# A change to a kernel

A Trainium2 kernel in raw Bass. Each change is traced through the code before it is run; then its result is given, and at the end why.

## The inputs

The reference program's inputs, by name, type and shape:

~~~text
L0_attn_x: float32 [2, 1024, 128]
L0_attn_in_proj_w: float32 [512, 128]
L0_attn_conv_w: float32 [256, 1, 4]
L0_attn_conv_b: float32 [256]
L0_attn_x_proj_w: float32 [96, 256]
L0_attn_dt_proj_w: float32 [256, 64]
L0_attn_dt_proj_b: float32 [256]
L0_attn_A_log: float32 [256, 16]
L0_attn_Dp: float32 [256]
L0_attn_out_proj_w: float32 [128, 256]
L0_ffn_weight: float32 [128, 128]
L0_ffn_bias: float32 [128]
L1_attn_A_log: float32 [16]
L1_attn_B: float32 [16, 128]
L1_attn_C: float32 [128, 16]
L1_attn_D: float32 [128]
L1_attn_W_delta: float32 [128, 128]
L1_attn_b_delta: float32 [128]
L1_ffn_Wr: float32 [128, 8]
L1_ffn_norm_w: float32 [8, 128]
L1_ffn_Wg: float32 [8, 128, 256]
L1_ffn_Wu: float32 [8, 128, 256]
L1_ffn_Wd: float32 [8, 256, 128]
L1_ffn_f_norm: float32 [128]
L1_ffn_fWg: float32 [128, 64]
L1_ffn_fWu: float32 [128, 64]
L1_ffn_fWd: float32 [64, 128]
~~~

## The kernel

This version passes the check below. Parts that the changes do not touch are left out, as marked.

~~~python
from contextlib import ExitStack
import concourse.bass as bass
from concourse import mybir
F32 = mybir.dt.float32
F32R = mybir.dt.float32r
F16 = mybir.dt.float16
BF16 = mybir.dt.bfloat16
F8 = mybir.dt.float8e4
U32 = mybir.dt.uint32
ALU = mybir.AluOpType
ACT = mybir.ActivationFunctionType
AX = mybir.AxisListType
P = 128
BATCH, LENGTH = 2, 1024
TOKENS = BATCH * LENGTH
CHUNK = 512
BLOCKS = CHUNK // P
CHUNKS = TOKENS // CHUNK
PER_BATCH = LENGTH // CHUNK
HALVES = 2
INNER = HALVES * P
STATE = 16
RANK = 64
TAPS = 4
EXPERTS = 8
HIDDEN = 256
SIDE = 64
CAPACITY = 512
LN_EPS = 1e-5
RMS_EPS = 1e-6
RING = 4
STEPS = CHUNKS * STATE
LEAD = 2
GROUP = 3
NETS = EXPERTS + 1
EXP_LN = "natural_log_exp_and_others"
PARAMS = {
    "ident": P, "conv_w": HALVES * TAPS, "conv_b": HALVES, "dt_b": HALVES, "a_log": HALVES * STATE,
    "skip": HALVES, "in_x": HALVES * P, "in_res": INNER, "x_proj": HALVES * 96, "dt_proj": INNER,
    "out_proj": HALVES * P, "ffn_w": P, "ffn_b": P, "l1_b": STATE, "l1_c": P, "l1_d": 1, "l1_delta": P,
    "l1_delta_b": 1, "l1_a_log": 1, "router": EXPERTS, "norm_w": EXPERTS, "f_norm": 1,
    "side_g": SIDE, "side_u": SIDE, "side_d": P, "before": P, "index": EXPERTS,
}
AT, _n = {}, 0
for _k, _w in PARAMS.items():
    AT[_k] = (_n, _w)
    _n += _w
PARAM_COLS = _n
FIRST_COLS = AT["out_proj"][0]
STEP = tuple(range(STATE))
_PRE = tuple(at - STATE for at in (1.5, 1.5, 2, 2, 3, 4, 4, 4))
_TAIL = tuple(at + STATE for at in (1, 2, 2.5, 2.6, 3.5, 4, 4.1, 5.5, 6, 6.5, 7, 7, 7.5, 7.6, 8, 8.5))
_GATE = tuple(STATE + at for at in (8, 10.5, 13) for e in range(GROUP))
_UP = tuple(STATE + at + e * 0.5 + 0.5 for at in (8, 10.5, 13) for e in range(GROUP))
def _later(places, by):
    return tuple(at + by for at in places)
PLACES = {
    "sync": {"pre": _PRE, "step": STEP, "fin": (33,)},
    "tensor": {"pre": _PRE, "skip": (1,), "finish": _later(STEP, 1.5), "tail": _TAIL, "gate": _GATE, "up": _UP,
               "down": _later(_UP, 1)},
    "scalar": {"pre": _PRE, "step": _later(STEP, -LEAD), "tail": _TAIL, "gate": _GATE, "fin": (32.5, 33)},
    "gpsimd": {"du": (-8,), "step": _later(STEP, -LEAD), "tail": _TAIL},
    "vector": {"delta": (-10.5,), "step": STEP, "finish": _later(STEP, 1.5), "tail": _TAIL, "join": _later(_UP, 0.5),
               "accum": _later(_UP, 1.5), "fin": (32.5, 33)},
}
class Marks:
    def __init__(self, sem, names):
        self.sem, self.names = sem, names.split()
        assert len(set(self.names)) == len(self.names)
    def done(self, c, name):
        return c * len(self.names) + self.names.index(name) + 1
def build(nc, x_t, params, w_gate, w_up, w_down, bc_dram, out):
    with ExitStack() as ctx:
        def sb(name, shape, dt=F32):
            return ctx.enter_context(nc.sbuf_tensor(name, shape, dt))
        def bank(name):
            return ctx.enter_context(nc.psum_tensor(name, [P, 512], F32))
        def sem(name):
            return ctx.enter_context(nc.semaphore(name))
        par = sb("par", [P, PARAM_COLS])
        def par_of(name):
            a, w = AT[name]
            return par[:, a:a + w]
        ident = par_of("ident")
        conv_w, conv_b, dt_b = par_of("conv_w"), par_of("conv_b"), par_of("dt_b")
        skip = par_of("skip")
        in_x = par_of("in_x").rearrange("p (h m) -> p h m", h=HALVES)
        in_res = par_of("in_res")
# ... lines 89 to 103 left out
        before = sb("before", [P, P], BF16)
# ... lines 105 to 110 left out
        sp_relu = sb("sp_relu", [P, HALVES, CHUNK])
        acc = sb("acc", [P, BLOCKS, P])
        x1 = sb("x1", [P, BLOCKS, P])
        hn = x1
        conv_diag = sp_relu[:, :, :].rearrange("p h (k d) -> p h k d", k=TAPS)
        ffn_t, ffn_t2, ffn_t3, ffn_big = (acc[:, i, :] for i in range(4))
        w_loaded = {"wg": gelu[:, 0:2, :, :].rearrange("p r f (e n) -> p (r f e) n", n=HIDDEN),
                    "wu": hidden[:, :, :, :].rearrange("p r f (e n) -> p (r f e) n", n=HIDDEN)}
        l1_ln = l1_abs = gelu[:, 0, 0, :]
        l1_exp = gelu[:, 0, 1, :]
        l1_relu = gelu[:, 1, 0, :]
        l1_sp = l1_t = gelu[:, 1, 1, :]
        l1_step, l1_decay = gelu[0:STATE, 2, 0, :], gelu[0:STATE, 2, 1, :]
        l1_drive = hidden[0:STATE, 1, 0, :]
        u = sb("u", [P, HALVES, CHUNK])
        res_gate = sb("res_gate", [P, 2, HALVES, CHUNK])
        low = sb("low", [RANK + 2 * STATE, 2, CHUNK])
        sp_abs = sb("sp_abs", [P, HALVES, CHUNK])
        sp_exp = sb("sp_exp", [P, HALVES, CHUNK])
        sp_ln = sp_abs
        delta = sb("delta", [P, 2, HALVES, CHUNK])
        du = sb("du", [P, 2, HALVES, CHUNK])
        b_row = sb("b_row", [P, 2, 2, CHUNK])
        c_row = sb("c_row", [P, 2, 2, CHUNK])
        decay = sb("decay", [P, RING, HALVES, CHUNK])
        drive = sb("drive", [P, RING, HALVES, CHUNK])
        state, product = drive, decay
        carry = sb("carry", [P, HALVES, STATE])
        stats = sb("stats", [P, BLOCKS, 6])
        moments = sb("moments", [P, BLOCKS, 2])
        var_log = sb("var_log", [P, BLOCKS])
        rstd = sb("rstd", [P, BLOCKS])
        shift = sb("shift", [P, BLOCKS])
        x1_bias = sb("x1_bias", [P, BLOCKS, P])
        x1_q = sb("x1_q", [P, CHUNK], F8)
        ffn_out = sb("ffn_out", [P, BLOCKS, P], F16)
        r2 = x2 = x1_bias
        x2_t = sb("x2_t", [P, CHUNK])
        l1_state = sb("l1_state", [STATE, 2, CHUNK])
        mean_sq = sb("mean_sq", [P, BLOCKS])
        rms = sb("rms", [P, BLOCKS])
        rms_inv = sb("rms_inv", [P, BLOCKS])
        scale3 = sb("scale3", [P, BLOCKS])
# ... lines 154 to 186 left out
        ps_pre = bank("ps_pre")
        ps_y = [bank("ps_y0"), bank("ps_y1")]
        ps_g = [bank("ps_g0"), bank("ps_g1")]
        ps_u = [bank("ps_u0"), bank("ps_u1")]
# ... lines 191 to 196 left out
        loaded_down = sem("loaded_down")
        stored = sem("stored")
        pool_const = sem("pool_const")
        setup_dve = Marks(sem("setup_dve"), "diag zero skip_diag rate ones clip small_a clip_half half_a "
                          "big small mask diff mix cast before l1_diag side_g side_u")
        setup_act = Marks(sem("setup_act"), "a_exp l1_exp conv0 conv1")
        setup_pe = Marks(sem("setup_pe"), "conv0 conv1")
        split_dve = sem("split_dve")
        pre_pe = Marks(sem("pre_pe"), "conv0 conv1 res0 res1 low dt0 dt1")
        skip_pe = sem("skip_pe")
        pre_act = Marks(sem("pre_act"), "u0 u1 gate0 gate1 low abs0 relu0 abs1 relu1 exp0 exp1 ln0 ln1")
        pre_dve = Marks(sem("pre_dve"), "t0 a0 b0 t1 a1 b1 delta0 delta1")
        du_pool = sem("du_pool")
        rows_out = sem("rows_out")
        b_in = [sem(f"b_in{i}") for i in range(2)]
        c_in = [sem(f"c_in{i}") for i in range(2)]
        decay_act = sem("decay_act")
        drive_pool = sem("drive_pool")
        state_dve = sem("state_dve")
        carry_dve = sem("carry_dve")
        product_dve = sem("product_dve")
        y_pe = sem("y_pe")
        tail_pe = Marks(sem("tail_pe"), "r1 x1t ffn x2t dlt bx mean r3 hnt logits counts")
        tail_act = Marks(sem("tail_act"), "l1 rstd1 x1 x1q ffn l2 rstd2 x2 x2t abs exp ln relu step decay "
                         "l3 rstd3 l4 rms hn hnt hi x3 exps acc")
        tail_dve = Marks(sem("tail_dve"), "yg0 yg1 st1 mo1 sh1 r2 st2 mo2 sh2 t a b sp drive scan st3 mo3 vr msq sh3 inv s3 "
                         "f3 lo lg top cen tot tinv probs sort where wf p1 p2 picked late over kept w0 w wsum xw red psum pbef")
        tail_pool = Marks(sem("tail_pool"), "bias")
        gate_pe = sem("gate_pe")
        gelu_act = sem("gelu_act")
        up_pe = sem("up_pe")
        hidden_dve = sem("hidden_dve")
        down_pe = sem("down_pe")
        acc_dve = sem("acc_dve")
        fin_act = Marks(sem("fin_act"), "l rstd result")
        fin_dve = Marks(sem("fin_dve"), "st mo sh")
        def after(eng, marks, c, name):
            eng.wait_ge(marks.sem, marks.done(c, name))
        def tokens(c):
            return c // PER_BATCH, c % PER_BATCH * CHUNK
        def block_of(ap, j):
            return ap[:, j * P:(j + 1) * P]
        def blocks_of(ap):
            return ap.rearrange("p (j d) -> p j d", j=BLOCKS)
        def run(engine, **parts):
            order = sorted((STATE * c + at, c, i, k) for i, kind in enumerate(parts) for c in range(CHUNKS)
                           for k, at in enumerate(PLACES[engine][kind]))
            kinds = list(parts.values())
            for _, c, i, k in order:
                kinds[i](c, k)
        block = ctx.enter_context(nc.Block())
        @block.sync
        def _(sp):
            sp.dma_start(par[:, 0:FIRST_COLS], params[:, 0:FIRST_COLS]).then_inc(loaded_first, 16)
            for c in range(CHUNKS):
                b, t0 = tokens(c)
                sp.dma_start(x_in[:, b, TAPS - 1 + t0:TAPS - 1 + t0 + CHUNK],
                             x_t[:, c * CHUNK:(c + 1) * CHUNK]).then_inc(loaded_x[c], 16)
                if c == 0:
                    sp.dma_start(par[:, FIRST_COLS:], params[:, FIRST_COLS:]).then_inc(loaded_rest, 16)
            sp.dma_start(w_loaded["wg"], w_gate).then_inc(loaded_gate, 16)
            sp.dma_start(w_loaded["wu"], w_up).then_inc(loaded_up, 16)
            sp.dma_start(wd[:], w_down).then_inc(loaded_down, 16)
            def pair(m, ring, arrived, row, used):
                c, n = divmod(2 * m, STATE)
                if m >= 2:
                    sp.wait_ge(used, 2 * (m - 2) + 2)
                if n == 0:
                    sp.wait_ge(rows_out, 16 * (c + 1))
                sp.dma_start(ring[:, m % 2, :, :],
                             bc_dram[c % 2, None, row + n:row + n + 2, :].broadcast_to([P, 2, CHUNK])).then_inc(arrived[m % 2], 16)
            def pre(c, k):
                if k == 4:
                    after(sp, pre_act, c, "low")
                    if c >= 2:
                        for i in range(2):
                            sp.wait_ge(b_in[i], 16 * STATE // 4 * (c - 1))
                            sp.wait_ge(c_in[i], 16 * STATE // 4 * (c - 1))
                    sp.dma_start(bc_dram[c % 2], low[RANK:RANK + 2 * STATE, c % 2, :]).then_inc(rows_out, 16)
            def step(c, n):
                g = c * STATE + n
                if g == 0:
                    pair(0, b_row, b_in, 0, drive_pool)
                    pair(0, c_row, c_in, STATE, product_dve)
                    pair(1, b_row, b_in, 0, drive_pool)
                if g % 2 == 0:
                    if g + 2 < STEPS:
                        pair(g // 2 + 1, c_row, c_in, STATE, product_dve)
                    if g + 4 < STEPS:
                        pair(g // 2 + 2, b_row, b_in, 0, drive_pool)
            def fin(c, k):
                after(sp, fin_act, c, "result")
                sp.dma_start(out[c * CHUNK:(c + 1) * CHUNK, :].rearrange("(j t) d -> t j d", j=BLOCKS),
                             result[:, :, :]).then_inc(stored, 16)
            run("sync", pre=pre, step=step, fin=fin)
            sp.wait_ge(stored, 16 * CHUNKS)
        @block.tensor
        def _(pe):
            mm, turn = nc.tensor.matmul, nc.tensor.transpose
            def setup():
                after(pe, setup_dve, 0, "diag")
                for h in range(HALVES):
                    for k in range(TAPS):
                        last = mm(block_of(ps_y[h][:, :], k), in_x[:, h, :], conv_diag[:, h, k, :], start=True, stop=True)
                    last.then_inc(setup_pe.sem, 1)
            def pre(c, k):
                q = c % 2
                b, t0 = tokens(c)
                if k < 2:
                    if k == 1:
                        after(pe, pre_act, c, "u0")
                    elif c:
                        after(pe, pre_act, c - 1, "relu1")
                    else:
                        after(pe, setup_act, 0, "conv1")
                        after(pe, setup_dve, 0, "zero")
                    pe.wait_ge(loaded_x[c], 16)
                    for tap in range(TAPS):
                        last = mm(ps_pre[:, :], conv_proj[:, k, tap, :], x_in[:, b, t0 + tap:t0 + tap + CHUNK],
                                  start=(tap == 0), stop=(tap == TAPS - 1))
                elif k < 4:
                    after(pe, pre_act, c, ("u1", "gate0")[k - 2])
                    last = mm(ps_pre[:, :], block_of(in_res, k - 2), x_in[:, b, TAPS - 1 + t0:TAPS - 1 + t0 + CHUNK],
                              start=True, stop=True)
                elif k == 4:
                    after(pe, pre_act, c, "gate1")
                    for h in range(HALVES):
                        last = mm(ps_pre[0:RANK + 2 * STATE, :], x_proj[:, h, :], u[:, h, :],
                                  start=(h == 0), stop=(h == 1))
                elif k < 7:
                    h = k - 5
                    after(pe, pre_act, c, ("low", "relu0")[h])
                    last = mm(ps_pre[:, :], dt_proj[0:RANK, h * P:(h + 1) * P], low[0:RANK, q, :], start=True, stop=True)
                if k < 7:
                    last.then_inc(pre_pe.sem, 1)
            def skip_in(c, k):
                if c == 0:
                    after(pe, setup_dve, 0, "skip_diag")
                    after(pe, pre_act, 0, "u1")
                else:
                    after(pe, tail_dve, c - 1, "yg1")
                for h in range(HALVES):
                    last = mm(ps_y[h][:, :], skip_diag[:, h, :], u[:, h, :], start=True, stop=False)
                last.then_inc(skip_pe, 1)
            def finish(c, n):
                g = c * STATE + n
                pe.wait_ge(product_dve, g + 1)
                for h in range(HALVES):
                    last = mm(ps_y[h][:, :], ident, product[:, g % RING, h, :], start=False, stop=(n == STATE - 1))
                last.then_inc(y_pe, 1)
            def tail(c, k):
                q = c % 2
                b, t0 = tokens(c)
                if k == 0:
                    after(pe, tail_dve, c, "yg1")
                    if c:
                        pe.wait_ge(hidden_dve, 2 * NETS * c)
                        pe.wait_ge(gelu_act, 2 * NETS * c)
                    for j in range(BLOCKS):
                        t = TAPS - 1 + t0 + j * P
                        mm(block_of(ps_u[1][:, :], j), x_in[:, b, t:t + P], ident, start=True, stop=False)
                        for h in range(HALVES):
                            last = mm(block_of(ps_u[1][:, :], j), res_gate[:, q, h, j * P:(j + 1) * P], out_proj[:, h, :],
                                      start=False, stop=(h == 1))
                    last.then_inc(tail_pe.sem, 1)
                if k == 2:
                    after(pe, tail_act, c, "x1")
                    for j in range(BLOCKS):
                        last = turn(block_of(ps_g[1][:, :], j), x1[:, j, :], ident)
                    last.then_inc(tail_pe.sem, 1)
                if k == 3:
                    after(pe, tail_act, c, "x1q")
                    for j in range(BLOCKS):
                        last = mm(block_of(ps_u[0][:, :], j), x1_q[:, j * P:(j + 1) * P], ffn_q[:, :], start=True, stop=True)
                    last.then_inc(tail_pe.sem, 1)
                if k == 5:
                    after(pe, tail_act, c, "x2")
                    for j in range(BLOCKS):
                        last = turn(block_of(ps_g[0][:, :], j), x2[:, j, :], ident)
                    last.then_inc(tail_pe.sem, 1)
                if k == 6:
                    after(pe, tail_act, c, "x2t")
                    mm(ps_u[0][:, :], par_of("l1_delta"), x2_t[:, :], start=True, stop=True).then_inc(tail_pe.sem, 1)
                    mm(ps_u[1][0:STATE, :], par_of("l1_b"), x2_t[:, :], start=True, stop=True).then_inc(tail_pe.sem, 1)
                if k == 7:
                    after(pe, tail_dve, c, "sp")
                    mm(ps_g[1][0:STATE, :], mean_w[:, :], l1_sp[:, :], start=True, stop=True).then_inc(tail_pe.sem, 1)
                if k == 8:
                    after(pe, tail_dve, c, "scan")
                    for j in range(BLOCKS):
                        mm(block_of(ps_g[0][:, :], j), x2_t[:, j * P:(j + 1) * P], l1_diag[:, :], start=True, stop=False)
                        last = mm(block_of(ps_g[0][:, :], j), l1_state[:, q, j * P:(j + 1) * P],
                                  par_of("l1_c")[0:STATE, :], start=False, stop=True)
                    last.then_inc(tail_pe.sem, 1)
                if k == 11:
                    after(pe, tail_act, c, "hn")
                    for j in range(BLOCKS):
                        last = turn(block_of(ps_u[0][:, :], j), hn[:, j, :], ident)
                    last.then_inc(tail_pe.sem, 1)
                if k == 12:
                    after(pe, tail_act, c, "hnt")
                    for j in range(BLOCKS):
                        last = mm(ps_g[1][:, j * EXPERTS:(j + 1) * EXPERTS], hn_t[:, j * P:(j + 1) * P],
                                  par_of("router"), start=True, stop=True)
                    last.then_inc(tail_pe.sem, 1)
                if k == 14:
# ... lines 403 to 405 left out
                    for j in range(BLOCKS):
                        o = ps_acc[:, j * EXPERTS:(j + 1) * EXPERTS]
                        mm(o, before[:, :], picked[:, j, :], start=True, stop=False)
                        for i in range(j):
                            mm(o, ones[:, :], picked[:, i, :], start=False, stop=False)
                        last = mm(o, ones[:, :], picked_before[:, :], start=False, stop=True)
                    last.then_inc(tail_pe.sem, 1)
            def layer_in(banks, kind, e, f):
                for i, (wp, hp) in enumerate(((0, 0), (0, 1), (1, 0))):
                    last = mm(banks[f][:, :], w_in[kind][wp][:, e, f * P:(f + 1) * P], hn_parts[hp][:, :],
                              start=(i == 0), stop=(i == 2))
                return last
            def gate(c, e):
                m = NETS * c + e
                if e == 0:
# ... lines 421 to 426 left out
                if e == EXPERTS:
                    pe.wait_ge(gelu_act, 2 * m)
                    mm(ps_g[0][0:SIDE, :], side_g[:, :], hn_t[:, :], start=True, stop=True).then_inc(gate_pe, 2)
                    return
                for f in range(2):
                    if e:
                        pe.wait_ge(gelu_act, 2 * (m - 1) + f + 1)
                    layer_in(ps_g, "wg", e, f).then_inc(gate_pe, 1)
            def up(c, e):
                m = NETS * c + e
                if e == EXPERTS:
                    pe.wait_ge(hidden_dve, 2 * m)
                    mm(ps_u[0][0:SIDE, :], side_u[:, :], hn_t[:, :], start=True, stop=True).then_inc(up_pe, 2)
                    return
                for f in range(2):
                    if e:
                        pe.wait_ge(hidden_dve, 2 * (m - 1) + f + 1)
                    layer_in(ps_u, "wu", e, f).then_inc(up_pe, 1)
            def down(c, e):
                m = NETS * c + e
                pe.wait_ge(hidden_dve, 2 * m + 2)
                if e:
                    pe.wait_ge(acc_dve, m)
                else:
                    after(pe, tail_dve, c, "late")
                for j in range(BLOCKS):
                    for f in range(2 if e < EXPERTS else 1):
                        if e < EXPERTS:
                            last = mm(block_of(ps_acc[:, :], j), hidden[:, m % 2, f, j * P:(j + 1) * P], wd[:, e, f, :],
                                      start=(f == 0), stop=(f == 1))
                        else:
                            last = mm(block_of(ps_acc[:, :], j), hidden[0:SIDE, m % 2, 0, j * P:(j + 1) * P],
                                      par_of("side_d")[0:SIDE, :], start=True, stop=True)
                last.then_inc(down_pe, 1)
            setup()
            run("tensor", pre=pre, skip=skip_in, finish=finish, tail=tail, gate=gate, up=up, down=down)
        @block.scalar
        def _(act):
            def do(marks, out_, in_, func, **kw):
                nc.scalar.activation(out_, in_, func, **kw).then_inc(marks.sem, 1)
            def copy(marks, out_, in_, **kw):
                nc.scalar.copy(out_, in_, **kw).then_inc(marks.sem, 1)
            def setup():
                act.wait_ge(loaded_first, 16)
                act.wait_ge(pool_const, 3)
                do(setup_act, decay_rate[:, :, :], par_of("a_log").rearrange("p (h n) -> p h n", h=HALVES), ACT.Exp)
                act.wait_ge(loaded_rest, 16)
                do(setup_act, l1_rate[:, :], par_of("l1_a_log")[0:STATE, :], ACT.Exp)
                for h in range(HALVES):
                    after(act, setup_pe, 0, f"conv{h}")
                    copy(setup_act, conv_proj[:, h, :, :], ps_y[h][:, :].rearrange("p (k d) -> p k d", k=TAPS))
            def pre(c, k):
                q = c % 2
                if k < 2:
                    after(act, pre_pe, c, f"conv{k}")
                    if c and k == 0:
                        act.wait_ge(du_pool, c)
                        act.wait_ge(skip_pe, c)
                    do(pre_act, u[:, k, :], ps_pre[:, :], ACT.Silu, bias=conv_b[:, k:k + 1])
# ... lines 486 to 497 left out
                elif k < 7:
                    h = k - 5
                    after(act, pre_pe, c, f"dt{h}")
                    if c and h == 0:
                        after(act, pre_dve, c - 1, "delta1")
                    do(pre_act, sp_abs[:, h, :], ps_pre[:, :], ACT.Abs, bias=dt_b[:, h:h + 1])
                    do(pre_act, sp_relu[:, h, :], ps_pre[:, :], ACT.Relu, bias=dt_b[:, h:h + 1])
                else:
                    for h in range(HALVES):
                        after(act, pre_act, c, f"abs{h}")
                        do(pre_act, sp_exp[:, h, :], sp_abs[:, h, :], ACT.Exp, scale=-1.0)
                    for h in range(HALVES):
                        after(act, pre_act, c, f"exp{h}")
                        do(pre_act, sp_ln[:, h, :], sp_exp[:, h, :], ACT.Ln, bias=1.0)
            def step(c, n):
                g = c * STATE + n
                if n == 0:
                    after(act, pre_dve, c, "delta1")
                if g == 0:
                    after(act, setup_dve, 0, "rate")
                if g >= RING:
                    act.wait_ge(y_pe, g - RING + 1)
                for h in range(HALVES):
                    nc.scalar.activation(decay[:, g % RING, h, :], delta[:, c % 2, h, :], ACT.Exp,
                                         scale=decay_rate[:, h, n:n + 1]).then_inc(decay_act, 1)
            def rsqrt(marks, c, log, log_name, in_, eps_, out_):
                do(marks, log, in_, ACT.Ln, bias=eps_)
                after(act, marks, c, log_name)
                do(marks, out_, log, ACT.Exp, scale=-0.5)
            def normalise(marks, out_, of, scales, shifts):
                for j in range(BLOCKS):
                    last = nc.scalar.activation(out_[:, j, :], of(j), ACT.Identity,
                                                bias=shifts[:, j:j + 1], scale=scales[:, j:j + 1])
                last.then_inc(marks.sem, 1)
            def tail(c, k):
                if k == 1:
                    after(act, tail_dve, c, "mo1")
                    rsqrt(tail_act, c, var_log[:, :], "l1", moments[:, :, 1], eps[:, 0:1], rstd[:, :])
                if k == 2:
                    after(act, tail_dve, c, "sh1")
                    normalise(tail_act, x1, lambda j: block_of(ps_u[1][:, :], j), rstd, shift)
                if k == 3:
                    after(act, tail_pe, c, "x1t")
                    copy(tail_act, x1_q[:, :], ps_g[1][:, :], saturate=False)
                if k == 4:
                    after(act, tail_pe, c, "ffn")
                    copy(tail_act, ffn_out[:, :, :], blocks_of(ps_u[0][:, :]))
                    after(act, tail_dve, c, "mo2")
                    rsqrt(tail_act, c, var_log[:, :], "l2", moments[:, :, 1], eps[:, 0:1], rstd[:, :])
                if k == 5:
                    after(act, tail_dve, c, "sh2")
                    normalise(tail_act, x2, lambda j: r2[:, j, :], rstd, shift)
                if k == 6:
                    after(act, tail_pe, c, "x2t")
                    copy(tail_act, x2_t[:, :], ps_g[0][:, :])
                if k == 7:
                    after(act, tail_pe, c, "dlt")
                    do(tail_act, l1_abs, ps_u[0][:, :], ACT.Abs, bias=par_of("l1_delta_b"))
                    after(act, tail_act, c, "abs")
                    do(tail_act, l1_exp, l1_abs, ACT.Exp, scale=-1.0)
                    after(act, tail_act, c, "exp")
                    do(tail_act, l1_ln, l1_exp, ACT.Ln, bias=1.0)
                    do(tail_act, l1_relu, ps_u[0][:, :], ACT.Relu, bias=par_of("l1_delta_b"))
                if k == 8:
                    after(act, tail_pe, c, "mean")
                    copy(tail_act, l1_step, ps_g[1][0:STATE, :])
                    do(tail_act, l1_decay, ps_g[1][0:STATE, :], ACT.Exp, scale=l1_rate[:, :])
                if k == 9:
                    after(act, tail_dve, c, "mo3")
                    rsqrt(tail_act, c, var_log[:, :], "l3", moments[:, :, 1], eps[:, 0:1], rstd[:, :])
                if k == 10:
                    after(act, tail_dve, c, "msq")
                    rsqrt(tail_act, c, var_log[:, :], "l4", mean_sq[:, :], eps[:, 1:2], rms[:, :])
                if k == 11:
                    after(act, tail_dve, c, "f3")
                    normalise(tail_act, hn, lambda j: block_of(ps_g[0][:, :], j), scale3, shift3)
                if k == 12:
                    after(act, tail_pe, c, "hnt")
                    copy(tail_act, hn_t[:, :], ps_u[0][:, :])
                    copy(tail_act, hn_parts[0][:, :], ps_u[0][:, :])
                    normalise(tail_act, x3, lambda j: block_of(ps_g[0][:, :], j), rstd, shift)
                if k == 13:
                    after(act, tail_dve, c, "cen")
                    do(tail_act, exps[:, :, :], centred[:, :, :], ACT.Exp)
                if k == 15:
                    after(act, tail_dve, c, "xw")
                    if c:
                        after(act, fin_act, c - 1, "result")
                    for j in range(BLOCKS):
                        last = nc.scalar.mul(acc[:, j, :], x3[:, j, :], x_weight[:, j:j + 1])
                    last.then_inc(tail_act.sem, 1)
            def gate(c, e):
                m = NETS * c + e
                rows = P if e < EXPERTS else SIDE
                for f in range(2 if e < EXPERTS else 1):
                    inc = 1 if e < EXPERTS else 2
                    act.wait_ge(gate_pe, 2 * m + f + inc)
                    if m >= GROUP:
                        act.wait_ge(hidden_dve, 2 * (m - GROUP) + 2)
                    nc.scalar.activation(gelu[0:rows, m % GROUP, f, :], ps_g[f][0:rows, :], ACT.Gelu).then_inc(gelu_act, inc)
                if e % GROUP == GROUP - 1:
                    nc.scalar.preload_act_table_set(EXP_LN)
            def fin(c, k):
                if k == 0:
                    after(act, fin_dve, c, "mo")
                    rsqrt(fin_act, c, var_log4[:, :], "l", moments4[:, :, 1], eps[:, 0:1], rstd4[:, :])
                if k == 1:
                    after(act, fin_dve, c, "sh")
                    if c:
                        act.wait_ge(stored, 16 * c)
                    normalise(fin_act, result, lambda j: acc[:, j, :], rstd4, shift4)
            setup()
            run("scalar", pre=pre, step=step, tail=tail, gate=gate, fin=fin)
        @block.gpsimd
        def _(pool):
            nc.gpsimd.memset(eps[:, 0:1], LN_EPS).then_inc(pool_const, 1)
            nc.gpsimd.memset(mean_w[:, :], 1.0 / P).then_inc(pool_const, 1)
            nc.gpsimd.memset(eps[:, 1:2], RMS_EPS).then_inc(pool_const, 1)
            def make_du(c, k):
                after(pool, pre_dve, c, "delta1")
                if c >= 2:
                    pool.wait_ge(drive_pool, STATE * (c - 1))
                nc.gpsimd.tensor_tensor(du[:, c % 2, :, :], delta[:, c % 2, :, :], u[:, :, :], ALU.mult).then_inc(du_pool, 1)
            def step(c, n):
                g = c * STATE + n
                if n == 0:
                    pool.wait_ge(du_pool, c + 1)
                pool.wait_ge(b_in[g // 2 % 2], 16 * (g // 4 + 1))
                if g >= RING:
                    pool.wait_ge(product_dve, g - RING + 1)
                    cc, nn = divmod(g - RING, STATE)
                    if cc % PER_BATCH == 0:
                        pool.wait_ge(carry_dve, (cc // PER_BATCH) * STATE + nn + 1)
                nc.gpsimd.tensor_tensor(drive[:, g % RING, :, :], du[:, c % 2, :, :],
                                        b_row[:, g // 2 % 2, n % 2:n % 2 + 1, :].broadcast_to([P, HALVES, CHUNK]),
                                        ALU.mult).then_inc(drive_pool, 1)
            def tail(c, k):
                if k == 2:
                    after(pool, tail_act, c, "x1")
                    nc.gpsimd.tensor_tensor(x1_bias[:, :, :], x1[:, :, :],
                                            par_of("ffn_b")[:, None, :].broadcast_to([P, BLOCKS, P]),
                                            ALU.add).then_inc(tail_pool.sem, 1)
            run("gpsimd", du=make_du, step=step, tail=tail)
        @block.vector
        def _(dve):
            v = nc.vector
            def do(marks, ins):
                ins.then_inc(marks.sem, 1)
            def own(marks, c, name):
                dve.wait_ge(marks.sem, marks.done(c, name))
            def setup():
                dve.wait_ge(loaded_first, 16)
                for h in range(HALVES):
                    for k in range(TAPS):
                        i = h * TAPS + k
                        last = v.tensor_scalar(conv_diag[:, h, k, :], ident, conv_w[:, i:i + 1], None, ALU.mult)
                do(setup_dve, last)
                do(setup_dve, v.memset(x_in[:, :, 0:TAPS - 1], 0.0))
                for h in range(HALVES):
                    last = v.tensor_scalar(skip_diag[:, h, :], ident, skip[:, h:h + 1], None, ALU.mult)
                do(setup_dve, last)
                dve.wait_ge(loaded_rest, 16)
                after(dve, setup_act, 0, "l1_exp")
                v.tensor_scalar(l1_rate[:, :], l1_rate[:, :], -1.0, None, ALU.mult)
# ... lines 662 to 665 left out
                own(setup_dve, 0, "clip")
                do(setup_dve, v.tensor_copy(ffn_small[:, :], ffn_t[:, :], saturate=False))
                do(setup_dve, v.tensor_scalar(ffn_t2[:, :], w, 448.0, -448.0, ALU.min, ALU.max))
                own(setup_dve, 0, "clip_half")
                do(setup_dve, v.tensor_scalar(ffn_half[:, :], ffn_t2[:, :], 0.5, None, ALU.mult, saturate=False))
                own(setup_dve, 0, "half_a")
                do(setup_dve, v.tensor_scalar(ffn_big[:, :], ffn_half[:, :], 2.0, None, ALU.mult))
# ... lines 673 to 678 left out
                own(setup_dve, 0, "mix")
                do(setup_dve, v.tensor_tensor(ffn_q[:, :], ffn_t3[:, :], ffn_t[:, :], ALU.add))
                do(setup_dve, v.tensor_copy(before[:, :], par_of("before")))
                do(setup_dve, v.scalar_tensor_tensor(l1_diag[:, :], ident, par_of("l1_d"), ident, ALU.mult, ALU.add))
                do(setup_dve, v.tensor_scalar(side_g[:, :], par_of("side_g"), par_of("f_norm"), None, ALU.mult))
                do(setup_dve, v.tensor_scalar(side_u[:, :], par_of("side_u"), par_of("f_norm"), None, ALU.mult))
                v.memset(picked_before[:, :], 0.0)
                v.memset(picked_sum[:, :], 0.0)
            def split(e):
                norm = par_of("norm_w")[:, e:e + 1]
                for i, (kind, loaded) in enumerate((("wg", loaded_gate), ("wu", loaded_up))):
                    dve.wait_ge(loaded, 16)
                    high, low_part = (x[:, e, :] for x in w_in[kind])
                    v.tensor_scalar(high, w_loaded[kind][:, e, :], norm, None, ALU.mult).then_inc(split_dve, 1)
                    dve.wait_ge(split_dve, 4 * e + 2 * i + 1)
                    v.scalar_tensor_tensor(low_part, w_loaded[kind][:, e, :], norm, high, ALU.mult,
                                           ALU.subtract).then_inc(split_dve, 1)
            def make_delta(c, k):
# ... lines 697 to 700 left out
                for h in range(HALVES):
                    do(pre_dve, v.tensor_scalar(delta[:, q, h, :], sp_exp[:, h, :], 1.0, -1.0, ALU.add, ALU.add))
                    own(pre_dve, c, f"t{h}")
                    do(pre_dve, v.tensor_tensor(delta[:, q, h, :], sp_ln[:, h, :], delta[:, q, h, :], ALU.subtract))
                    own(pre_dve, c, f"a{h}")
                    do(pre_dve, v.tensor_tensor(delta[:, q, h, :], delta[:, q, h, :], sp_exp[:, h, :], ALU.add))
                for h in range(HALVES):
                    own(pre_dve, c, f"b{h}")
                    do(pre_dve, v.tensor_tensor(delta[:, q, h, :], delta[:, q, h, :], sp_relu[:, h, :], ALU.add))
            def step(c, n):
                g = c * STATE + n
                first = c % PER_BATCH == 0
                dve.wait_ge(drive_pool, g + 1)
                if not first:
                    dve.wait_ge(carry_dve, (c // PER_BATCH) * STATE + n + 1)
                for h in range(HALVES):
                    dve.wait_ge(decay_act, 2 * g + h + 1)
                    v.tensor_tensor_scan(state[:, g % RING, h, :], decay[:, g % RING, h, :], drive[:, g % RING, h, :],
                                         0.0 if first else carry[:, h, n:n + 1], ALU.mult, ALU.add).then_inc(state_dve, 1)
            def finish(c, n):
                g = c * STATE + n
                if c == 0 and n % 2 == 0:
                    split(n // 2)
                dve.wait_ge(state_dve, 2 * g + 2)
                dve.wait_ge(c_in[g // 2 % 2], 16 * (g // 4 + 1))
                v.tensor_tensor(product[:, g % RING, :, :], state[:, g % RING, :, :],
                                c_row[:, g // 2 % 2, n % 2:n % 2 + 1, :].broadcast_to([P, HALVES, CHUNK]),
                                ALU.mult).then_inc(product_dve, 1)
                if c % PER_BATCH == 0:
                    v.tensor_copy(carry[:, :, n:n + 1], state[:, g % RING, :, CHUNK - 1:CHUNK]).then_inc(carry_dve, 1)
            def layer_norm_stats(marks, c, of, st, mo):
                for j in range(BLOCKS):
                    last = v.bn_stats(stats[:, j, :], of(j))
                do(marks, last)
                own(marks, c, st)
                for j in range(BLOCKS):
                    last = v.bn_aggr(moments[:, j, :], stats[:, j, :])
                do(marks, last)
            def layer_norm_shift(marks, act_marks, c, r, means, scales, shifts):
                after(dve, act_marks, c, r)
                do(marks, v.scalar_tensor_tensor(shifts[:, :], means, -1.0, scales[:, :], ALU.mult, ALU.mult))
            def each(ap):
                return ap[:, :, None].broadcast_to([P, BLOCKS, EXPERTS])
            def tail(c, k):
                q = c % 2
                if k == 0:
                    dve.wait_ge(y_pe, STATE * (c + 1))
                    for h in range(HALVES):
                        do(tail_dve, v.tensor_tensor(res_gate[:, q, h, :], res_gate[:, q, h, :], ps_y[h][:, :], ALU.mult))
                if k == 1:
                    after(dve, tail_pe, c, "r1")
                    layer_norm_stats(tail_dve, c, lambda j: block_of(ps_u[1][:, :], j), "st1", "mo1")
                if k == 2:
                    layer_norm_shift(tail_dve, tail_act, c, "rstd1", moments[:, :, 0], rstd, shift)
                if k == 4:
                    after(dve, tail_act, c, "ffn")
                    after(dve, tail_pool, c, "bias")
                    do(tail_dve, v.tensor_tensor(r2[:, :, :], ffn_out[:, :, :], x1_bias[:, :, :], ALU.add))
                    own(tail_dve, c, "r2")
                    layer_norm_stats(tail_dve, c, lambda j: r2[:, j, :], "st2", "mo2")
                if k == 5:
                    layer_norm_shift(tail_dve, tail_act, c, "rstd2", moments[:, :, 0], rstd, shift)
                if k == 7:
                    after(dve, tail_act, c, "relu")
                    do(tail_dve, v.tensor_scalar(l1_t[:, :], l1_exp[:, :], 1.0, -1.0, ALU.add, ALU.add))
                    own(tail_dve, c, "t")
                    do(tail_dve, v.tensor_tensor(l1_t[:, :], l1_ln[:, :], l1_t[:, :], ALU.subtract))
                    own(tail_dve, c, "a")
                    do(tail_dve, v.tensor_tensor(l1_t[:, :], l1_t[:, :], l1_exp[:, :], ALU.add))
                    own(tail_dve, c, "b")
                    do(tail_dve, v.tensor_tensor(l1_sp[:, :], l1_t[:, :], l1_relu[:, :], ALU.add))
                if k == 8:
                    after(dve, tail_act, c, "decay")
                    do(tail_dve, v.tensor_tensor(l1_drive[:, :], l1_step[:, :], ps_u[1][0:STATE, :], ALU.mult))
                    own(tail_dve, c, "drive")
                    first = c % PER_BATCH == 0
                    do(tail_dve, v.tensor_tensor_scan(l1_state[:, q, :], l1_decay[:, :], l1_drive[:, :],
                                                      0.0 if first else l1_state[:, 1 - q, CHUNK - 1:CHUNK],
                                                      ALU.mult, ALU.add))
                if k == 9:
                    after(dve, tail_pe, c, "r3")
# ... lines 782 to 788 left out
                if k == 11:
                    after(dve, tail_act, c, "rms")
                    own(tail_dve, c, "sh3")
                    do(tail_dve, v.scalar_tensor_tensor(rms_inv[:, :], mean_sq[:, :], RMS_EPS, rms[:, :], ALU.add, ALU.mult))
                    do(tail_dve, v.tensor_tensor(scale3[:, :], rstd[:, :], rms[:, :], ALU.mult))
                    do(tail_dve, v.tensor_tensor(shift3[:, :], shift[:, :], rms[:, :], ALU.mult))
# ... lines 795 to 805 left out
                if k == 14:
                    after(dve, tail_act, c, "exps")
                    do(tail_dve, v.tensor_reduce(total[:, :], exps[:, :, :], AX.X, ALU.add))
                    own(tail_dve, c, "tot")
                    do(tail_dve, v.reciprocal(total_inv[:, :], total[:, :]))
# ... lines 811 to 827 left out
                    own(tail_dve, c, "p2")
                    do(tail_dve, v.tensor_tensor(picked[:, :, :], pick1[:, :, :], pick2[:, :, :], ALU.add))
                if k == 15:
                    after(dve, tail_pe, c, "counts")
# ... lines 832 to 837 left out
                    own(tail_dve, c, "over")
                    do(tail_dve, v.tensor_scalar(kept[:, :], overflow, -1.0, 1.0, ALU.mult, ALU.add))
                    do(tail_dve, v.tensor_tensor(weight0[:, :, :], probs[:, :, :], picked[:, :, :], ALU.mult))
                    own(tail_dve, c, "w0")
                    do(tail_dve, v.tensor_tensor(weight, weight0[:, :, :], each(kept), ALU.mult))
                    own(tail_dve, c, "w")
                    do(tail_dve, v.tensor_reduce(weight_sum[:, :], weight, AX.X, ALU.add))
                    own(tail_dve, c, "wsum")
                    do(tail_dve, v.tensor_scalar(x_weight[:, :], weight_sum[:, :], 2.0, None, ALU.add))
# ... lines 847 to 851 left out
            def join(c, e):
                m = NETS * c + e
                rows = P if e < EXPERTS else SIDE
                inc = 1 if e < EXPERTS else 2
                if m >= 2:
                    dve.wait_ge(down_pe, m - 1)
                for f in range(2 if e < EXPERTS else 1):
                    dve.wait_ge(gelu_act, 2 * m + f + inc)
                    dve.wait_ge(up_pe, 2 * m + f + inc)
                    v.tensor_tensor(hidden[0:rows, m % 2, f, :], gelu[0:rows, m % GROUP, f, :], ps_u[f][0:rows, :],
                                    ALU.mult).then_inc(hidden_dve, inc)
            def accum(c, e):
                m = NETS * c + e
                dve.wait_ge(down_pe, m + 1)
                if e:
                    dve.wait_ge(acc_dve, m)
                else:
                    after(dve, tail_act, c, "acc")
                for j in range(BLOCKS):
                    last = v.scalar_tensor_tensor(acc[:, j, :], block_of(ps_acc[:, :], j), net_weight[:, j, e:e + 1],
                                                  acc[:, j, :], ALU.mult, ALU.add)
                last.then_inc(acc_dve, 1)
            def fin(c, k):
                if k == 0:
                    dve.wait_ge(acc_dve, NETS * (c + 1))
                    for j in range(BLOCKS):
                        last = v.bn_stats(stats4[:, j, :], acc[:, j, :])
                    do(fin_dve, last)
                    own(fin_dve, c, "st")
                    for j in range(BLOCKS):
                        last = v.bn_aggr(moments4[:, j, :], stats4[:, j, :])
                    do(fin_dve, last)
                if k == 1:
                    layer_norm_shift(fin_dve, fin_act, c, "rstd", moments4[:, :, 0], rstd4, shift4)
            setup()
            run("vector", delta=make_delta, step=step, finish=finish, tail=tail, join=join, accum=accum, fin=fin)
def kernel(**inputs):
# ... lines 889 to 892 left out
    def halves(w):
        return w.reshape(HALVES, P, -1).transpose(1, 0, 2).reshape(P, -1)
    def padded(w):
        return np.concatenate([w, np.zeros((P - w.shape[0], w.shape[1]), w.dtype)])
# ... lines 897 to 935 left out
    ins = [nc.dram_tensor(k, w.shape, F32, kind="ExternalInput").ap() for k, w in arrays.items()]
    ins.append(nc.dram_tensor("bc_dram", (2, 2 * STATE, CHUNK), F32, kind="Internal").ap())
    out = nc.dram_tensor("out", (TOKENS, P), F32, kind="ExternalOutput").ap()
# ... lines 939 to 942 left out
~~~

## The check

Each version is built for the chip and then run in the instruction-level simulator with its race detector on. The run must end, and the outputs must be finite and agree with the reference within bounds. A version can fail by a data race, a semaphore race, a deadlock, NaN or inf, wrong values, a read of memory that it has not written, or a refusal by the build. The simulator fills memory that was never written with NaN and refuses most reads of bytes that still belong to an earlier tile. The race detector takes semaphore waits and drains, with what follows from them, as order. Queue order serves between TensorE's matmuls and transposes, except in the row-tile case below; on another engine it does not order a compute instruction's write after an earlier compute instruction's read, whatever the distance. It also counts as data races, when nothing orders them, two engines on one PSUM bank and 32-partition quadrant, reads included; two matmuls from different row tiles of one tiling mode into one bank and quadrant; and two Pool instructions in which different Q7 cores both read or both write the same 16 partitions, the cores being counted from each operand's start partition. A wait on an engine's compute instruction covers its earlier compute instructions. Most reads of SBUF or PSUM bytes last written under another tensor's name are refused, padding included.

## Change 1, to the kernel above

~~~diff
--- before.py
+++ after.py
@@ -28,7 +28,7 @@
 CAPACITY = 512
 LN_EPS = 1e-5
 RMS_EPS = 1e-6
-RING = 4
+RING = 5
 STEPS = CHUNKS * STATE
 LEAD = 2
 GROUP = 3
@@ -48,18 +48,18 @@
 PARAM_COLS = _n
 FIRST_COLS = AT["out_proj"][0]
 STEP = tuple(range(STATE))
-_PRE = tuple(at - STATE for at in (1.5, 1.5, 2, 2, 3, 4, 4, 4))
-_TAIL = tuple(at + STATE for at in (1, 2, 2.5, 2.6, 3.5, 4, 4.1, 5.5, 6, 6.5, 7, 7, 7.5, 7.6, 8, 8.5))
+_PRE = tuple(at - STATE for at in (1.7, 1.7, 2, 2, 3, 4, 4, 4))
+_TAIL = tuple(at + STATE for at in (1.5, 2, 2.5, 2.6, 3.5, 4, 4.1, 5.5, 6, 6.5, 7, 7, 7.5, 7.6, 8, 8.5))
 _GATE = tuple(STATE + at for at in (8, 10.5, 13) for e in range(GROUP))
 _UP = tuple(STATE + at + e * 0.5 + 0.5 for at in (8, 10.5, 13) for e in range(GROUP))
 def _later(places, by):
     return tuple(at + by for at in places)
 PLACES = {
     "sync": {"pre": _PRE, "step": STEP, "fin": (33,)},
-    "tensor": {"pre": _PRE, "skip": (1,), "finish": _later(STEP, 1.5), "tail": _TAIL, "gate": _GATE, "up": _UP,
+    "tensor": {"pre": _PRE, "skip": (1.6,), "finish": _later(STEP[1::2], 2.5), "tail": _TAIL, "gate": _GATE, "up": _UP,
                "down": _later(_UP, 1)},
     "scalar": {"pre": _PRE, "step": _later(STEP, -LEAD), "tail": _TAIL, "gate": _GATE, "fin": (32.5, 33)},
-    "gpsimd": {"du": (-8,), "step": _later(STEP, -LEAD), "tail": _TAIL},
+    "gpsimd": {"du": (-LEAD - 0.5,), "step": _later(STEP, -LEAD), "pair": _later(STEP[1::2], 1.6), "tail": _TAIL},
     "vector": {"delta": (-10.5,), "step": STEP, "finish": _later(STEP, 1.5), "tail": _TAIL, "join": _later(_UP, 0.5),
                "accum": _later(_UP, 1.5), "fin": (32.5, 33)},
 }
@@ -129,7 +129,7 @@
         sp_exp = sb("sp_exp", [P, HALVES, CHUNK])
         sp_ln = sp_abs
         delta = sb("delta", [P, 2, HALVES, CHUNK])
-        du = sb("du", [P, 2, HALVES, CHUNK])
+        du = sb("du", [P, HALVES, CHUNK])
         b_row = sb("b_row", [P, 2, 2, CHUNK])
         c_row = sb("c_row", [P, 2, 2, CHUNK])
         decay = sb("decay", [P, RING, HALVES, CHUNK])
@@ -215,6 +215,7 @@
         state_dve = sem("state_dve")
         carry_dve = sem("carry_dve")
         product_dve = sem("product_dve")
+        pair_pool = sem("pair_pool")
         y_pe = sem("y_pe")
         tail_pe = Marks(sem("tail_pe"), "r1 x1t ffn x2t dlt bx mean r3 hnt logits counts")
         tail_act = Marks(sem("tail_act"), "l1 rstd1 x1 x1q ffn l2 rstd2 x2 x2t abs exp ln relu step decay "
@@ -339,10 +340,10 @@
                     last = mm(ps_y[h][:, :], skip_diag[:, h, :], u[:, h, :], start=True, stop=False)
                 last.then_inc(skip_pe, 1)
             def finish(c, n):
-                g = c * STATE + n
-                pe.wait_ge(product_dve, g + 1)
+                g = c * STATE + 2 * n + 1
+                pe.wait_ge(pair_pool, g // 2 + 1)
                 for h in range(HALVES):
-                    last = mm(ps_y[h][:, :], ident, product[:, g % RING, h, :], start=False, stop=(n == STATE - 1))
+                    last = mm(ps_y[h][:, :], ident, product[:, g % RING, h, :], start=False, stop=(g % STATE == STATE - 1))
                 last.then_inc(y_pe, 1)
             def tail(c, k):
                 q = c % 2
@@ -516,7 +517,7 @@
                 if g == 0:
                     after(act, setup_dve, 0, "rate")
                 if g >= RING:
-                    act.wait_ge(y_pe, g - RING + 1)
+                    act.wait_ge(pair_pool if (g - RING) % 2 == 0 else y_pe, (g - RING) // 2 + 1)
                 for h in range(HALVES):
                     nc.scalar.activation(decay[:, g % RING, h, :], delta[:, c % 2, h, :], ACT.Exp,
                                          scale=decay_rate[:, h, n:n + 1]).then_inc(decay_act, 1)
@@ -615,9 +616,9 @@
             nc.gpsimd.memset(eps[:, 1:2], RMS_EPS).then_inc(pool_const, 1)
             def make_du(c, k):
                 after(pool, pre_dve, c, "delta1")
-                if c >= 2:
-                    pool.wait_ge(drive_pool, STATE * (c - 1))
-                nc.gpsimd.tensor_tensor(du[:, c % 2, :, :], delta[:, c % 2, :, :], u[:, :, :], ALU.mult).then_inc(du_pool, 1)
+                if c:
+                    pool.wait_ge(drive_pool, STATE * c)
+                nc.gpsimd.tensor_tensor(du[:, :, :], delta[:, c % 2, :, :], u[:, :, :], ALU.mult).then_inc(du_pool, 1)
             def step(c, n):
                 g = c * STATE + n
                 if n == 0:
@@ -628,16 +629,21 @@
                     cc, nn = divmod(g - RING, STATE)
                     if cc % PER_BATCH == 0:
                         pool.wait_ge(carry_dve, (cc // PER_BATCH) * STATE + nn + 1)
-                nc.gpsimd.tensor_tensor(drive[:, g % RING, :, :], du[:, c % 2, :, :],
+                nc.gpsimd.tensor_tensor(drive[:, g % RING, :, :], du[:, :, :],
                                         b_row[:, g // 2 % 2, n % 2:n % 2 + 1, :].broadcast_to([P, HALVES, CHUNK]),
                                         ALU.mult).then_inc(drive_pool, 1)
+            def pair_up(c, n):
+                g = c * STATE + 2 * n + 1
+                pool.wait_ge(product_dve, g + 1)
+                nc.gpsimd.tensor_tensor(product[:, g % RING, :, :], product[:, g % RING, :, :],
+                                        product[:, (g - 1) % RING, :, :], ALU.add).then_inc(pair_pool, 1)
             def tail(c, k):
                 if k == 2:
                     after(pool, tail_act, c, "x1")
                     nc.gpsimd.tensor_tensor(x1_bias[:, :, :], x1[:, :, :],
                                             par_of("ffn_b")[:, None, :].broadcast_to([P, BLOCKS, P]),
                                             ALU.add).then_inc(tail_pool.sem, 1)
-            run("gpsimd", du=make_du, step=step, tail=tail)
+            run("gpsimd", du=make_du, step=step, pair=pair_up, tail=tail)
         @block.vector
         def _(dve):
             v = nc.vector
@@ -744,7 +750,7 @@
             def tail(c, k):
                 q = c % 2
                 if k == 0:
-                    dve.wait_ge(y_pe, STATE * (c + 1))
+                    dve.wait_ge(y_pe, STATE // 2 * (c + 1))
                     for h in range(HALVES):
                         do(tail_dve, v.tensor_tensor(res_gate[:, q, h, :], res_gate[:, q, h, :], ps_y[h][:, :], ALU.mult))
                 if k == 1:
~~~

### Trace

1. The diff by hunk.
 - `RING` 4 to 5: `decay`/`product` and `drive`/`state` get five slots.
 - Places: `_PRE` starts at 1.7, `_TAIL` at 1.5, `skip` at 1.6. PE `finish` is every second step at +2.5, `du` at -2.5, and a new Pool kind `pair` at +1.6.
 - `du` loses its chunk slot.
 - New semaphore `pair_pool`.
 - PE `finish`: one matmul pair per two steps, waiting on `pair_pool`.
 - ACT `step`: slot reuse waits on `pair_pool` or `y_pe`.
 - `make_du`: waits on `drive_pool` from c = 1.
 - Pool `step` reads `du[:, :, :]`; new `pair_up`.
 - DVE tail k = 0: `y_pe` target is 8 per chunk.

2. Space. `decay` and `drive` each grow from 16 to 20 KiB per partition, and `du` shrinks from 8 to 4, so the net is +4 KiB. Several allocations (`gelu`, `w_in`, `wd` and others) lie in omitted lines. The total cannot be formed, so this stays a residual risk. One more semaphore keeps the printed list below the 256 on the core, of which some are reserved.

3. Names and shapes. `run` looks up `PLACES["gpsimd"]["pair"]`, which exists. It has eight entries, so `n` runs 0..7 and g = 16c+1, 16c+3, ..., 16c+15. PE `finish` has eight entries too. `pair_up` is a Pool add of two [128, 2, 512] F32 SBUF operands into the first one's exact bytes. Pool may access SBUF, no PSUM is involved, and every operand starts at partition 0.

4. Does `pair_up` read finished products? It waits `product_dve >= g+1`. DVE increments once per product, so for g = 1 the value 2 covers products 0 and 1; for g = 63 the value 64 covers 62 and 63. The slots for g = 1 are 1 and 0; for g = 15 they are 0 and 4; for g = 63 they are 3 and 2. Adjacent steps never share a slot, and both sources were written as `product`.

5. Could ACT overwrite a slot still in use? Decay g takes over the slot of g-5.
 - g = 5: old step 0 is even, and the wait is `pair_pool >= 1`. Pair 0 read product 0, so slot 0 is free. PE never reads even slots.
 - g = 6: old step 1 is odd, `y_pe >= 1`, which is PE's read of slot 1. PE itself waited on the pair's write.
 - g = 20: old step 15, `y_pe >= 8`, pair index 7.
 - g = 63: old step 58, `pair_pool >= 30`, pair index 29, steps 58 and 59.
 The scan's read of old decay and the product's write precede `product_dve`, which the pair waited for. Reuse is ordered on both parities.

6. The Pool also rereads slots: pair g-4 reads slot (g-5) % 5, which pair g writes. Between them stand decay g (after `pair_pool`), the scan, product g and the Pool's wait on `product_dve`. That chain orders it.

7. Drive slots. Pool step g waits `product_dve >= g-4`, which is product g-5, and `carry_dve` when the old chunk was even. For g = 21, old step 16 is chunk 1, with no carry copy to wait for. For g = 5 the value is `carry_dve >= 1`. Both readers of `state` have finished before the overwrite.

8. Is a single `du` safe? For c = 1, `make_du` waits `drive_pool >= 16`: steps 0..15 have read the old values. Pool step 16 then waits `du_pool >= 2`. Pool order places step 15 of chunk 0 at 13, du of chunk 1 at 13.5, step 16 at 14, so the wait can be met. For c = 3 it is `drive_pool >= 48`, issued at 45 and waited at 45.5. The late read of `u` at 16c-2.5 is protected by ACT's `du_pool >= c` before the next chunk's u, at 16(c-1)+1.7.

9. Could the new queue order deadlock? Pair g sits at g+1.6 on the Pool. Its product is at g+1.5 on DVE, behind scan g+1 at g+1. That scan needs drive g+1, at g-1 on the Pool, ahead of the pair. PE finish for odd g is at g+2.5. ACT decay s is at s-2: for even s-5 it needs the pair at s-2.4; for odd, PE finish at s-2.5. Both lie earlier. In the middle, decay 22 at 20 needs the pair of step 17, on PE at 19.5. PE items before that include skip 17.6, pre of chunk 2 from 17.7 on and chunk 0's tail at 18.5 and 18.6. Their ACT partners precede 20, so no circle forms.

10. The chunk boundary, c = 0 into 1. PE finish 15 is at 17.5 and PE tail k = 0 also at 17.5. The sort key has equal place and chunk, and `finish` has the lower kind index, so finish is first. DVE tail k = 0 at 17.5 waits `y_pe >= 8`; at the same place product 16 belongs to chunk 1 and sorts later. The pair of step 15 is on the Pool at 16.6, its product at 16.5. Next come skip of chunk 1 at 17.6, waiting for `yg1` of chunk 0, and pre of chunk 2 at 17.7. ACT's `skip_pe >= 2` is satisfied by that skip. In the last chunk `y_pe >= 32` equals the 32 pair increments.

11. PSUM. `skip_in` starts ps_y0 and ps_y1 with `start=True` at 16c+1.6, and the first finish follows at 16c+3.5. DVE's read of the previous sum is finished because skip waits for `yg1`. `stop` is set at g % 16 == 15. The accumulated sum is skip plus eight pair sums, the same sixteen terms. The Trainium skill (PSUM page) says bits are cleared by the first matmul of a group; here that is still the skip matmul, since nothing of this group precedes it.

12. Row rings. `c_row` pair g/2+1 still waits `product_dve`, and `b_row` pair g/2+2 still waits `drive_pool >= g+2`, with step g+1 at Pool place g-1. New Pool pairs ahead of it need only products at lower places. The Pool's tail at 18.5 waits for ACT `x1` at 18.5, which depends on DVE `sh1` at 18.5 and PE `r1` at 17.5. The Pool pair of step 17 comes at 18.6, and nobody leading to `x1` needs it. ACT's next decay, 21, is at 19. That closes.

13. Omitted lines. Parts of `pre` and `make_delta` are omitted, so any wait there on `du_pool` or `y_pe` cannot be judged. For delta's two slots, du of chunk c-2 is covered through ACT's `du_pool` wait before a later chunk's u. The res_gate slot of chunk c-2 is read by PE at 16c-14.5, and the new gates are written from place 16c-14, so the sequence still runs forward.

14. Weighing. No race, circular wait or wrong count emerges in printed code. The riskiest new access is ACT overwriting a slot the Pool pair or PE may still read; `act.wait_ge(pair_pool if (g - RING) % 2 == 0 else y_pe, (g - RING) // 2 + 1)` closes it. What remains is 4 KiB of extra space and the unseen waits. The forecast is a pass, with a build refusal for space as the main alternative.

Verdict before the run: it passes the check (chance of passing: 85 in 100).

### Result

The version passed the check.

## Why change 1 passed

A near version deadlocked:

~~~text
DeadlockException: Deadlock detected!
simulate(): machine quiescent with 44 timeline(s) still parked — deadlock:
  core 0 I-114: parked on SemWait { wait: SyncWait { sync_type: semaphore, id: 117, ant_name: Some("pre_act"), wait_mode: sem_ge_imm, wait_value: Some(31), wait_reg: None }, receive_overhead_ns: 0 }
  core 0 I-1709: parked on SemWait { wait: SyncWait { sync_type: semaphore, id: 130, ant_name: Some("pair_pool"), wait_mode: sem_ge_imm, wait_value: Some(9), wait_reg: None }, receive_overhead_ns: 8 }
[cut]
~~~

From that version to this one (the hunks that bear on the fault; 4 others are left out):

~~~diff
--- before.py
+++ after.py
@@ -29,5 +29,5 @@
 LN_EPS = 1e-5
 RMS_EPS = 1e-6
-RING = 4
+RING = 5
 STEPS = CHUNKS * STATE
 LEAD = 2
@@ -518,5 +518,5 @@
                     after(act, setup_dve, 0, "rate")
                 if g >= RING:
-                    act.wait_ge(pair_pool if g % 2 == 0 else y_pe, (g - RING) // 2 + 1)
+                    act.wait_ge(pair_pool if (g - RING) % 2 == 0 else y_pe, (g - RING) // 2 + 1)
                 for h in range(HALVES):
                     nc.scalar.activation(decay[:, g % RING, h, :], delta[:, c % 2, h, :], ACT.Exp,
~~~

It could most easily have broken where ACT reuses a `decay` slot at the start of a chunk. Three orders meet there:
- Pool's tail k = 2 (place 18.5) waits for ACT's `x1`.
- ACT issues `x1` at 18.5.
- Pool's pair of steps 16 and 17 follows at 18.6.

In the near version `RING = 4`, and decay 20 (ACT place 18) waits `pair_pool >= (20 - 4) // 2 + 1` = 9. That is the printed wait value. The ninth increment is the 18.6 pair, queued behind the Pool tail. The tail waits for `x1`, which is queued behind decay 20, so the circle closes. The other printed wait, `pre_act` 31 = 2 * 13 + 5, is chunk 2's `low` (place 19). It fits SP stuck downstream. The message does not print the Pool's wait, so that link is read from the code.

With `RING = 5`, decay 20 replaces step 15 and waits `y_pe >= 8`, given by PE at 17.5. The value 9 is first needed by decay 21 at 19, after `x1`. `(g - RING) % 2 == 0` keeps odd old steps on `y_pe`. Keeping `g % 2` with five slots would free an odd step's slot before PE's read (not run). The rule comes from the code: each queue runs in order, and a wait blocks what follows it.

On a chip. No chip run of this version is shown, and a pass in the simulator leaves that open.

The trace in hindsight. The forecast was right. Step 12 decided it, with step 9 for the general places: `x1` at 18.5 comes before decay 21 at 19, and nothing leading to `x1` needs the 18.6 pair.

Two statements are false. Step 5: "PE never reads even slots"; PE reads the slots of odd steps, and with five slots step 15 is in slot 0. Only even steps' products go unread by PE. Step 8: "ACT's `du_pool >= c` before the next chunk's u, at 16(c-1)+1.7"; for the read at 16c-2.5 the guard is `du_pool >= c+1`, at 16c+1.7. Neither changes the finding.

Step 2 lacked the space total, and step 13 rested partly on left-out waits. The pass settles both doubts for the build and simulator.

To carry over. When slot reuse in a ring is made to wait on work issued later by another engine, place that work against every cross-engine wait queued ahead of it, chunk boundaries included. When the ring length changes parity, derive the semaphore choice from the replaced step.
